# Early load of the first expert item, a new SBUF overlay for the expert phase, and the first chunk's modulation shared between two engines

A Trainium2 kernel in raw Bass, reviewed for correctness before it was run.

## The reference

~~~python
import numpy as np
import jax
import jax.numpy as jnp
def _softmax(x, axis=-1):
    return jax.nn.softmax(x, axis=axis)
def _gelu(x):
    return jax.nn.gelu(x, approximate=True)
def _silu(x):
    return jax.nn.silu(x)
def _sigmoid(x):
    return jax.nn.sigmoid(x)
def _layernorm(x, axis=-1, eps=1e-05):
    m = jnp.mean(x, axis=axis, keepdims=True)
    v = jnp.var(x, axis=axis, keepdims=True)
    return (x - m) / jnp.sqrt(v + eps)
def _scatter_add(tgt, idx, src, axis=0):
    return tgt.at[idx].add(src)
def _segment_sum(src, seg, n):
    return jax.ops.segment_sum(src, seg, n)
kernel_name = 'mk_cond_seq_d1_seqx_r4_0dc797'
def setup_inputs(seed: int=0):
    np.random.seed(seed)
    _w = jnp.asarray
    def _rec_inputs():
        import jax
        import jax.numpy as jnp
        _rk = jax.random.key(seed)
        x = 1.648e-05 + 1 * jax.random.normal(jax.random.fold_in(_rk, 1), (32, 64, 288), jnp.float32)
        _lenS = 64 - jax.random.randint(jax.random.fold_in(_rk, 7), (32,), 0, max(1, 64 // 4) + 1, jnp.int32)
        _lenS2 = 64 - jax.random.randint(jax.random.fold_in(_rk, 8), (32,), 0, max(1, 64 // 4) + 1, jnp.int32)
        cond_1152 = 0.00914911 + 1.00357 * jax.random.normal(jax.random.fold_in(_rk, 11), (32, 288), jnp.float32)
        return (x, cond_1152)
    x, cond_1152 = _rec_inputs()
    def _L0_cond_setup():
        import jax, jax.numpy as jnp
        import numpy as np
        NUM_HEADS = 16
        NUM_EXPERTS = 4
        TOP_K = 2
        LN_EPS = 1e-06
        def _ln(h):
            mu = jnp.mean(h, axis=-1, keepdims=True)
            var = jnp.var(h, axis=-1, keepdims=True)
            return (h - mu) * jax.lax.rsqrt(var + LN_EPS)
        def _modulate(h, shift, scale):
            return h * (1.0 + scale[:, None, :]) + shift[:, None, :]
        key = jax.random.key(seed)
        ks = jax.random.split(key, 12)
        B, N, C = (8, 256, 288)
        H = 4 * C
        E = NUM_EXPERTS
        s = 0.02
        return {'x': jax.random.normal(ks[0], (B, N, C), jnp.float32), 'c': jax.random.normal(ks[1], (B, C), jnp.float32), 'w_adaln': jax.random.normal(ks[2], (C, 6 * C), jnp.float32) * s, 'b_adaln': jnp.zeros((6 * C,), jnp.float32), 'w_qkv': jax.random.normal(ks[3], (C, 3 * C), jnp.float32) * s, 'b_qkv': jnp.zeros((3 * C,), jnp.float32), 'w_proj': jax.random.normal(ks[4], (C, C), jnp.float32) * s, 'b_proj': jnp.zeros((C,), jnp.float32), 'w_gate': jax.random.normal(ks[5], (C, E), jnp.float32) * s, 'w1': jax.random.normal(ks[6], (E, C, H), jnp.float32) * s, 'b1': jnp.zeros((E, H), jnp.float32), 'w2': jax.random.normal(ks[7], (E, H, C), jnp.float32) * s, 'b2': jnp.zeros((E, C), jnp.float32)}
    _L0_cond_all = _L0_cond_setup()
    _L0_cond_in = {k: v for k, v in _L0_cond_all.items() if k in ('w_adaln', 'b_adaln', 'w_qkv', 'b_qkv', 'w_proj', 'b_proj', 'w_gate', 'w1', 'b1', 'w2', 'b2')}
    del _L0_cond_all
    return {'x': x, 'cond_1152': cond_1152, 'L0_cond_w_adaln': _L0_cond_in['w_adaln'], 'L0_cond_b_adaln': _L0_cond_in['b_adaln'], 'L0_cond_w_qkv': _L0_cond_in['w_qkv'], 'L0_cond_b_qkv': _L0_cond_in['b_qkv'], 'L0_cond_w_proj': _L0_cond_in['w_proj'], 'L0_cond_b_proj': _L0_cond_in['b_proj'], 'L0_cond_w_gate': _L0_cond_in['w_gate'], 'L0_cond_w1': _L0_cond_in['w1'], 'L0_cond_b1': _L0_cond_in['b1'], 'L0_cond_w2': _L0_cond_in['w2'], 'L0_cond_b2': _L0_cond_in['b2']}
def reference(x, cond_1152, L0_cond_w_adaln, L0_cond_b_adaln, L0_cond_w_qkv, L0_cond_b_qkv, L0_cond_w_proj, L0_cond_b_proj, L0_cond_w_gate, L0_cond_w1, L0_cond_b1, L0_cond_w2, L0_cond_b2):
    import jax
    import jax.numpy as jnp
    def _L0_cond_ref(x, c, w_adaln, b_adaln, w_qkv, b_qkv, w_proj, b_proj, w_gate, w1, b1, w2, b2):
        import jax, jax.numpy as jnp
        import numpy as np
        NUM_HEADS = 16
        NUM_EXPERTS = 4
        TOP_K = 2
        LN_EPS = 1e-06
        def _ln(h):
            mu = jnp.mean(h, axis=-1, keepdims=True)
            var = jnp.var(h, axis=-1, keepdims=True)
            return (h - mu) * jax.lax.rsqrt(var + LN_EPS)
        def _modulate(h, shift, scale):
            return h * (1.0 + scale[:, None, :]) + shift[:, None, :]
        B, N, C = x.shape
        nh = NUM_HEADS
        hd = C // nh
        mod = jax.nn.silu(c) @ w_adaln + b_adaln
        sh_msa, sc_msa, g_msa, sh_mlp, sc_mlp, g_mlp = jnp.split(mod, 6, axis=-1)
        h = _modulate(_ln(x), sh_msa, sc_msa)
        qkv = (h @ w_qkv + b_qkv).reshape(B, N, 3, nh, hd).transpose(2, 0, 3, 1, 4)
        q, k, v = (qkv[0], qkv[1], qkv[2])
        attn = jax.nn.softmax(jnp.einsum('bhqd,bhkd->bhqk', q, k) * hd ** (-0.5), axis=-1)
        o = jnp.einsum('bhqk,bhkd->bhqd', attn, v).transpose(0, 2, 1, 3).reshape(B, N, C)
        o = o @ w_proj + b_proj
        x = x + g_msa[:, None, :] * o
        xn = _modulate(_ln(x), sh_mlp, sc_mlp)
        xf = xn.reshape(-1, C)
        gate_logits = xf @ w_gate
        topk_logits, topk_idx = jax.lax.top_k(gate_logits, TOP_K)
        gates = jax.nn.softmax(topk_logits, axis=-1)
        cw = jnp.sum(jax.nn.one_hot(topk_idx, NUM_EXPERTS, dtype=xf.dtype) * gates[..., None], axis=1)
        hmid = jax.nn.gelu(jnp.einsum('tc,ech->eth', xf, w1) + b1[:, None, :], approximate=True)
        eo = jnp.einsum('eth,ehc->etc', hmid, w2) + b2[:, None, :]
        moe = jnp.einsum('te,etc->tc', cw, eo).reshape(B, N, C)
        return x + g_mlp[:, None, :] * moe
    x = _L0_cond_ref(x, cond_1152, L0_cond_w_adaln, L0_cond_b_adaln, L0_cond_w_qkv, L0_cond_b_qkv, L0_cond_w_proj, L0_cond_b_proj, L0_cond_w_gate, L0_cond_w1, L0_cond_b1, L0_cond_w2, L0_cond_b2)
    return x
_drawn_inputs = setup_inputs
def setup_inputs(seed=0):
    import zlib
    import numpy as np
    out = dict(_drawn_inputs(seed))
    spreads = {'L0_cond_b_adaln': (0.0, 0.425),
     'L0_cond_b_qkv': (0.0, 0.8),
     'L0_cond_b_proj': (0.0, 0.344),
     'L0_cond_b1': (0.0, 0.8),
     'L0_cond_b2': (0.0, 0.505)}
    factors = {'L0_cond_w_qkv': 7.832,
     'L0_cond_w_proj': 5.242,
     'L0_cond_w_gate': 2.843,
     'L0_cond_w1': 2.678}
    for name, (base, spread) in spreads.items():
        noise = np.random.default_rng([zlib.crc32(name.encode()), seed]).standard_normal(out[name].shape)
        drawn = base * np.exp(spread * noise) if base else spread * noise
        out[name] = jnp.asarray(drawn.astype(out[name].dtype))
    for name, factor in factors.items():
        out[name] = (out[name] * factor).astype(out[name].dtype)
    return out
~~~

## The kernel before

This version passed the check below.

Parts that the change does not touch are left out, as marked.

~~~python
from contextlib import ExitStack
import concourse.bass as bass
from concourse import mybir
FP32 = mybir.dt.float32
FP32R = mybir.dt.float32r
I32 = mybir.dt.int32
BF16 = mybir.dt.bfloat16
ALU = mybir.AluOpType
ACT = mybir.ActivationFunctionType
AX = mybir.AxisListType
P = 128
PAIRS = [(0, 0), (0, 3), (3, 0), (1, 1), (1, 4), (4, 1), (2, 2)]
REST, LO = 2, 3
def adaln_moe_kernel(nc, x, cond, w_ada, b_ada, w_qkv, b_qkv, w_proj, b_proj, w_gate, w1, b1, w2, b2, out):
    B, N, C = x.shape
    E, _, H = w1.shape
    NH = 16
    HD = C // NH
    T = B * N
    NT = T // P
    TPC = 4
    NC = NT // TPC
    CT = TPC * P
    BPC = CT // N
    KF = C // P
    CR = C - KF * P
    KT = KF + 1
    REP = P // CR
    CX = KT * P
    HG = NH // 4
    HW = 32
    VW = HD + 1
    HJ = H // P
    SCALE = float(HD) ** -0.5
    EPS = 1e-6
    MODN = 6 * C // 4
    IT = 2
    IR = IT * P
    ITEMS = T // IR
    TOP = 2
    MOST = TOP * ITEMS + E - 1
    ALL_ITEMS = MOST + ITEMS + 1
    REGION = T + 2 * IR
    XW = CX + 2 * E
    FT = 2
    POOL_J = 3
    SLOTS = 4
    FAR = 2.0 ** 15
    assert E * REGION < FAR
    SH_A, SC_A, G_A, SH_M, SC_M, G_M = (k * C for k in range(6))
    x_v = x.rearrange("b n c -> (b n) c").rearrange("(i p) c -> p i c", p=P)
    out_v = out.rearrange("b n c -> (b n) c").rearrange("(i p) c -> p i c", p=P)
    SEQS = P // N
    mods_dram = nc.dram_tensor("mods_scratch", [B, 6 * C], FP32, kind="Internal").ap()
    rows_dram = nc.dram_tensor("rows_scratch", [E * REGION, XW], FP32, kind="Internal").ap()
    res_dram = nc.dram_tensor("results_scratch", [TOP * T + IR, C], FP32, kind="Internal").ap()
# ... lines 57 to 59 left out
    with ctx:
        def sb(name, shape, dt=FP32, scope=ctx):
            return scope.enter_context(nc.sbuf_tensor(name, shape, dt))
        def sem(name):
            return ctx.enter_context(nc.semaphore(name))
        ps = ctx.enter_context(nc.psum_tensor("ps", [P, 8, 512], FP32))
# ... lines 66 to 115 left out
        i_n = sb("i_n", [P, E])
        i_tri = sb("i_tri", [P, E, E])
        i_before = sb("i_before", [P, E])
        i_skip = sb("i_skip", [P, E])
        i_number = sb("i_number", [P, ALL_ITEMS])
        i_from = sb("i_from", [P, ALL_ITEMS, E - 1])
        i_row = sb("i_row", [P, ALL_ITEMS])
        per_expert = sb("per_expert", [P, 3, E], I32)
        item_row = sb("item_row", [P, ALL_ITEMS], I32)
        sa = ExitStack()
        wqk = sb("wqk", [P, 5, 2 * NH, HW], FP32R, sa)
        wv = sb("wv", [P, 5, C], FP32R, sa)
        wp = sb("wp", [P, 5, C], FP32R, sa)
        wg = sb("wg", [P, KT, E], FP32, sa)
        bqk = sb("bqk", [P, 2, HG], FP32, sa)
        bv_b = sb("bv_b", [P, C], FP32, sa)
        bp_b = sb("bp_b", [P, C], FP32, sa)
        stats = sb("stats", [P, NT, 6], FP32, sa)
        mv = sb("mv", [P, NT, 2], FP32, sa)
        rstd = sb("rstd", [P, NT], FP32, sa)
        mv2 = sb("mv2", [P, 2, 2], FP32, sa)
        stats2 = sb("stats2", [P, 2, 6], FP32, sa)
        rstd2 = sb("rstd2", [P, 2], FP32, sa)
        mods1 = sb("mods1", [P, TPC, 2, C], FP32, sa)
        mods2 = sb("mods2", [P, TPC, 3, C], FP32, sa)
        y1 = sb("y1", [P, TPC, CX], FP32, sa)
        y2 = sb("y2", [P, TPC, XW], FP32, sa)
        yT = sb("yT", [P, 2, KT, P], FP32, sa)
        h1 = sb("h1", [P, 5, CT], FP32R, sa)
        va = sb("va", [P, TPC, NH, SEQS, VW], FP32, sa)
        mpad = sb("mpad", [P, HG, P], FP32, sa)
        rden = sb("rden", [N, 2, NH // 2, SEQS], FP32, sa)
        o_sb = sb("o_sb", [P, 2, CX], FP32, sa)
        ox = sb("ox", [P, 2, 5, P], FP32R, sa)
        pj = sb("pj", [P, 2, C], FP32, sa)
        assert 9 * C + KT * B <= TPC * 3 * C
        mods2_flat = mods2[:].rearrange("p i k c -> p (i k c)")
        mod_sb = mods2_flat[0:B, 0:6 * C]
        c_sb = mods2_flat[0:B, 6 * C:9 * C].rearrange("b (k c) -> b k c", c=C)
        sT = mods2_flat[:, 9 * C:9 * C + KT * B].rearrange("p (k b) -> p k b", b=B)
        kTb = sb("kTb", [P, HG, CT], BF16, sa)
        sa.close()
        w1s.append(sb("w1s_1", [P, 5, HJ, P], FP32R))
        w2s.append(sb("w2s_1", [P, 2, HJ, C], FP32R))
        xr = sb("xr", [P, IT, XW])
        xT = sb("xT", [P, 5, IR], FP32R)
        h32 = sb("h32", [P, 2, IR])
        hs = sb("hs", [P, 2, HJ, IR], FP32R)
        next_w = sb("next_w", [P, IT, 2 * E])
        item_w = sb("item_w", [P, IT])
        item_to = sb("item_to", [P, IT], I32)
        y_add = sb("y_add", [P, IT, C])
        y_out = sb("y_out", [P, IT, C])
        gm = sb("gm", [P, NT, C])
        res = sb("res", [P, SLOTS, FT, C])
        ld_c, ld_ada, ld_x, ld_qkv, ld_wp = map(sem, ("ld_c", "ld_ada", "ld_x", "ld_qkv", "ld_wp"))
        ld_bqk, ld_small, ld_b1, ld_w1, ld_w2 = map(sem, ("ld_bqk", "ld_small", "ld_b1", "ld_w1", "ld_w2"))
        ld_mods1, ld_mods2, ld_b2, mods_out, stored = map(
            sem, ("ld_mods1", "ld_mods2", "ld_b2", "mods_out", "stored"))
        ld_rows, pads_out, scattered = sem("ld_rows"), sem("pads_out"), sem("scattered")
        rows_out, rows_sent, results_sent = sem("rows_out"), sem("rows_sent"), sem("results_sent")
        ld_res = [sem(f"ld_res{k}") for k in range(SLOTS)]
        ld_low, low_gated, low_added = sem("ld_low"), sem("low_gated"), sem("low_added")
        ld_gm, ld_x0 = sem("ld_gm"), sem("ld_x0")
        router_chain = sem("router_chain")
        pool_chain, ident_ready, bias_set, consts_ready, pads_ready = map(
            sem, ("pool_chain", "ident_ready", "bias_set", "consts_ready", "pads_ready"))
        wqk_ready, wv_ready, wp_ready, bqk_ready = map(sem, ("wqk_ready", "wv_ready", "wp_ready", "bqk_ready"))
        e_ready, s_ready, sT_done, sT_ready, mod_done, mod_ready = map(
            sem, ("e_ready", "s_ready", "sT_done", "sT_ready", "mod_done", "mod_ready"))
        var1_ready, rstd1_ready = sem("var1_ready"), sem("rstd1_ready")
        dve_chain, passed = sem("dve_chain"), sem("passed")
        y1_norm, y1_ready, t1_done, h1_hi, h1_ready = map(sem, ("y1_norm", "y1_ready", "t1_done", "h1_hi", "h1_ready"))
        qk_done, qk_read, kTb_ready, qTb_ready, kblk_zero, kblk_ready, v_done, v_ready = map(sem, ("qk_done", "qk_read", "kTb_ready", "qTb_ready", "kblk_zero", "kblk_ready", "v_done", "v_ready"))
        mx_done, red_done, mt_done, add_done, st_done = map(
            sem, ("mx_done", "red_done", "mt_done", "add_done", "st_done"))
        exp_done, pv_done, o_ready = map(sem, ("exp_done", "pv_done", "o_ready"))
        ot_done, ox_hi, ox_ready, pj_done, pj_read, x2_ready = map(
            sem, ("ot_done", "ox_hi", "ox_ready", "pj_done", "pj_read", "x2_ready"))
        var2_ready, rstd2_ready, y2_norm, y2_ready, t2_done, yT_ready = map(
            sem, ("var2_ready", "rstd2_ready", "y2_norm", "y2_ready", "t2_done", "yT_ready"))
        lg_done, lg_ready, rmax_ready, rexp_ready, sel_ready, rt_done, rt_read, route_ready, items_ready = map(
# ... lines 198 to 215 left out
        def load_split(eng, dst, w, s):
            eng.dma_start(dst[:, 0:KF, :], w[0:KF * P, :].rearrange("(k p) n -> p k n", p=P)).then_inc(s, 16)
            for r in range(REP):
                eng.dma_start(dst[CR * r:CR * (r + 1), KF, :], rows_rep(w)).then_inc(s, 16)
        SPLIT_LD = 16 * (REP + 1)
        def rep_last(ap, n):
            return ap[:, KF * P:C].unsqueeze(1).broadcast_to([ap.shape[0], n, CR])
        def order(more):
# ... lines 224 to 253 left out
        ROWS_OUT = 16 * TOP * TPC
# ... lines 255 to 257 left out
        def over_items(eng, e, item, *between):
            eng.wait_ge(items_ready, 1)
            items = eng.value_load(per_expert[0:1, 0, bass.ds(e, 1)], min_val=0, max_val=ITEMS)
            first = eng.value_load(per_expert[0:1, 1, bass.ds(e, 1)], min_val=0, max_val=MOST)
# ... lines 262 to 269 left out
        def _(sp):
            sp.dma_start(c_sb[:, 0, :], cond).then_inc(ld_c, 16)
            sp.dma_start(x_sb[:, 0:TPC, :], x_v[:, 0:TPC, :]).then_inc(ld_x0, 16)
            sp.dma_start(w_ada_sb[:, 0:KF, :],
                         w_ada[0:KF * P, :].rearrange("(k p) n -> p k n", p=P)).then_inc(ld_ada, 16)
            sp.dma_start(w_ada_sb[0:CR, KF, :], rows_rep(w_ada)).then_inc(ld_ada, 16)
            sp.dma_start(w_ada_sb[CR:CR + 1, KF, :], b_ada.unsqueeze(0)).then_inc(ld_ada, 16)
            for c in range(1, NC):
                sp.dma_start(x_sb[:, TPC * c:TPC * (c + 1), :],
# ... lines 279 to 292 left out
            with sp.Fori(0, NC - 1) as c:
                sp.wait_ge(x2_ready, upto(TPC * c))
                sp.wait_ge(y2_ready, upto(TPC * c))
                spread(mods2, c, G_A, 3, ld_mods2)
                sp.wait_ge(y1_ready, upto(TPC * c + TPC))
                spread(mods1, c + 1, SH_A, 2, ld_mods1)
            sp.wait_ge(y2_ready, upto(NT - TPC))
            sp.wait_ge(x2_ready, upto(NT - TPC))
            spread(mods2, NC - 1, G_A, 3, ld_mods2)
            sp.wait_ge(mx_done, upto(NT))
            load_split(sp, w1_raw, w1[0], ld_w1)
            sp.wait_ge(pv_done, upto(NT))
            sp.dma_start(w2_raw[:], w2[0].rearrange("(p j) c -> p j c", j=HJ)).then_inc(ld_w2, 16)
            sp.wait_ge(items_ready, 1)
            end = [sp.value_load(per_expert[0:1, 2, e:e + 1], min_val=REGION * e, max_val=REGION * e + T)
                   for e in range(E)]
            def load_rows(n):
                row = sp.value_load(item_row[0:1, bass.ds(n, 1)], min_val=0, max_val=E * REGION - IR)
                sp.dma_start(xr[:], rows_dram[bass.ds(row, IR), :].rearrange("(i p) c -> p i c", p=P)
                             ).then_inc(ld_rows, 16)
            sp.wait_ge(rows_sent, upto(NC))
            with sp.If(end[0] >= IR):
                load_rows(0)
            for e in range(E):
                for n in range(2 if e == E - 1 else 1):
                    sp.dma_start(rows_dram[bass.ds(end[e] + IR * n, IR), :].rearrange("(p j) c -> p j c", j=IT),
                                 pad_rows[:]).then_inc(pads_out, 16)
            with sp.If(end[0] < 2 * IR):
                sp.wait_ge(pads_out, 16 * (E + 1))
            with sp.If(end[0] < IR):
                load_rows(0)
            def item(n):
                wait_apart(sp, t_done, upto(IT * n + IT))
                wait_apart(sp, next_kept, upto(n + 1))
                load_rows(n + 1)
# ... lines 328 to 353 left out
            def load_results(k):
                sp.dma_start(res[:, k % SLOTS], res_v[:, 1, FT * k:FT * (k + 1), :]).then_inc(ld_res[k % SLOTS], 16)
            for k in range(SLOTS):
                load_results(k)
            for k in range(NT // FT):
                sp.wait_ge(res_ready, k + 1)
                sp.dma_start(out_v[:, FT * k:FT * (k + 1), :],
                             x_sb[:, FT * k:FT * (k + 1), :]).then_inc(stored, 16)
                if k + SLOTS < NT // FT:
                    load_results(k + SLOTS)
            sp.wait_ge(stored, 16 * (NT // FT))
        @block.gpsimd
        def _(pool):
# ... lines 367 to 383 left out
            nc.gpsimd.memset(ones[:], 1.0).then_inc(consts_ready, 1)
            nc.gpsimd.memset(before[:], 1.0).then_inc(router_chain, 1)
            nc.gpsimd.memset(pad_rows[:], 0.0).then_inc(router_chain, 1)
            pool.wait_ge(router_chain, 2)
            nc.gpsimd.affine_select(out=before[:], in_=before[:], compare_op=ALU.is_gt, fill=0.0, base=0,
                                    pattern=[[1, P]], channel_multiplier=-1).then_inc(consts_ready, 1)
            nc.gpsimd.iota(pad_rows[:, :, CX + E:XW].bitcast(I32), pattern=[[1, IT], [0, E]], base=TOP * T,
                           channel_multiplier=IT).then_inc(consts_ready, 1)
            nc.gpsimd.iota(token_i[:], pattern=[[P, NT]], base=0, channel_multiplier=1).then_inc(consts_ready, 1)
            nc.gpsimd.iota(first_i[:], pattern=[[REGION, E], [IR, ITEMS]], base=0,
                           channel_multiplier=0).then_inc(consts_ready, 1)
            nc.gpsimd.iota(number_i[:], pattern=[[1, ALL_ITEMS]], base=0, channel_multiplier=0).then_inc(consts_ready, 1)
            def rstd1(tiles, n, links):
                pool.wait_ge(var1_ready, n)
                nc.gpsimd.tensor_scalar(rstd[:, tiles], mv[:, tiles, 1], EPS, None, ALU.add).then_inc(pool_chain, 1)
                pool.wait_ge(pool_chain, links)
                nc.gpsimd.tensor_tensor(rstd[:, tiles], rstd[:, tiles], minus_half[:, tiles],
                                        ALU.pow).then_inc(rstd1_ready, 1)
            def modulate1(c, links):
                pool.wait_ge(ld_mods1, 16 * SEQS * c + 16 * SEQS)
                for i in range(TPC):
                    y = y1[:, i, 0:C]
                    pool.wait_ge(y1_norm, upto(TPC * c + i + 1))
                    nc.gpsimd.tensor_tensor(y, y, mods1[:, i, 1, :], ALU.mult).then_inc(pool_chain, 1)
                    pool.wait_ge(pool_chain, links + 2 * i + 1)
                    nc.gpsimd.tensor_tensor(y1[:, i, C:CX].rearrange("p (r n) -> p r n", n=CR),
                                            rep_last(y, REP - 1), rep_last(mods1[:, i, 0, :], REP - 1),
                                            ALU.add).then_inc(pool_chain, 1)
                    pool.wait_ge(pool_chain, links + 2 * i + 2)
                    nc.gpsimd.tensor_tensor(y, y, mods1[:, i, 0, :], ALU.add).then_inc(y1_ready, 1)
            def tile_norm(t, c, links):
                wait_apart(pool, var2_ready, upto(TPC * c + t + 1))
                nc.gpsimd.tensor_scalar(rstd2[:, t % 2:t % 2 + 1], mv2[:, t % 2, 1:2], EPS, None,
                                        ALU.add).then_inc(pool_chain, 1)
                pool.wait_ge(pool_chain, links)
                nc.gpsimd.tensor_tensor(rstd2[:, t % 2:t % 2 + 1], rstd2[:, t % 2:t % 2 + 1], minus_half[:, 0:1],
                                        ALU.pow).then_inc(rstd2_ready, 1)
                pool.wait_ge(y2_norm, upto(TPC * c + t + 1))
                y = y2[:, t, 0:C]
                nc.gpsimd.tensor_tensor(y, y, mods2[:, t, 2, :], ALU.mult).then_inc(pool_chain, 1)
                pool.wait_ge(pool_chain, links + 1)
                nc.gpsimd.tensor_tensor(y2[:, t, C:CX].rearrange("p (r n) -> p r n", n=CR),
                                        rep_last(y, REP - 1), rep_last(mods2[:, t, 1, :], REP - 1),
                                        ALU.add).then_inc(pool_chain, 1)
                pool.wait_ge(pool_chain, links + 2)
                nc.gpsimd.tensor_tensor(y, y, mods2[:, t, 1, :], ALU.add).then_inc(y2_ready, 1)
            def chunk(c, more):
                links = BEFORE + LINKS * c
                pool.wait_ge(ld_mods2, 16 * SEQS * c + 16 * SEQS)
                if more:
                    modulate1(c + 1, links)
# ... lines 435 to 442 left out
                pool.sem_inc(rows_sent, 1)
            def send_rows(h, c):
                wait_apart(pool, route_ready, upto(2 * c + h + 1))
                for i in (2 * h, 2 * h + 1):
                    for choice in range(TOP):
                        nc.gpsimd.indirect_dma_start(
                            rows_dram, bass.IndirectOffsetOnAxis(ap=places[:, choice, i, 0:1], axis=0), y2[:, i, :],
                            None).then_inc(rows_out, 16)
            LINKS = 5 * TPC
            BEFORE = 5 + 2 * TPC
            rstd1(slice(0, TPC), 1, 4)
            modulate1(0, 4)
            for weight_split in (wqk_ready, wv_ready, wp_ready):
                pool.wait_ge(weight_split, 1)
            nc.gpsimd.memset(kblk[:], 0.0).then_inc(kblk_zero, 1)
            rstd1(slice(TPC, NT), 2, BEFORE)
            with pool.Fori(0, NC - 1) as c:
                chunk(c, True)
            chunk(NC - 1, False)
            def item(n):
                wait_apart(pool, y_ready, upto(n + 1))
                for i in range(IT):
                    nc.gpsimd.indirect_dma_start(
                        res_dram, bass.IndirectOffsetOnAxis(ap=item_to[:, i:i + 1], axis=0), y_out[:, i, :],
                        None).then_inc(scattered, 16)
                wait_apart(pool, scattered, 16 * IT * n + 16 * IT)
                pool.sem_inc(results_sent, 1)
            w1_in = w1_raw[:].rearrange("p k (q j) -> p k j q", j=HJ)
# ... lines 471 to 483 left out
            def add_low(c):
                if c == 0:
                    pool.wait_ge(ld_low, 16)
                    pool.wait_ge(ld_gm, 16 * SEQS)
                tiles = slice(TPC * c, TPC * (c + 1))
                nc.gpsimd.tensor_tensor(res_low[:, tiles], res_low[:, tiles], gm[:, tiles], ALU.mult).then_inc(low_gated, 1)
                pool.wait_ge(low_gated, c + 1)
                nc.gpsimd.tensor_tensor(x_sb[:, tiles], x_sb[:, tiles], res_low[:, tiles], ALU.add).then_inc(low_added, 1)
            with pool.Fori(0, E // 2 - 1) as e:
                expert(2 * e, 0)
# ... lines 494 to 497 left out
        def _(act):
# ... lines 499 to 509 left out
            act.dma_start(wg[:, 0:KF, :], w_gate[0:KF * P, :].rearrange("(k p) n -> p k n", p=P)).then_inc(ld_small, 16)
            act.dma_start(wg[0:CR, KF, :], rows_rep(w_gate)).then_inc(ld_small, 16)
            load_split(act, wp_raw, w_proj, ld_wp)
            for e in range(E):
# ... lines 514 to 519 left out
            def job(name, c, bank):
                kind, i = name
                if kind == "T1":
                    act.wait_ge(t1_done, upto(TPC * c + i + 1))
                    hi_of_tile(h1[:, 0:KT, P * i:P * (i + 1)], bank).then_inc(h1_hi, 1)
                elif kind == "QK":
                    qk, g = (1, i) if i < HG else (0, i - HG)
# ... lines 527 to 580 left out
            def prepare(n):
                for i in range(IT):
                    wait_apart(act, t_done, upto(IT * n + i + 1))
                    copy(xT[:, 0:KT, P * i:P * (i + 1)],
                         ps[:, 6 + i, 0:KT * P].rearrange("p (k t) -> p k t", t=P)).then_inc(xT_hi, 1)
            def expert(e, q):
# ... lines 587 to 594 left out
                def next_w1(first):
                    with act.If(e < E - 1):
                        wait_apart(act, s2_done, upto(IT * first))
                        w1_hi(e + 1, 1 - q)
                def next_w2(first):
                    with act.If(e < E - 1):
                        w2_hi(e + 1, 1 - q)
                over_items(act, e, item, next_w1, next_w2)
            act.wait_ge(ld_b1, 16)
            w1_hi(0, 0)
            w2_hi(0, 0)
            act.wait_ge(items_ready, 1)
            act.wait_ge(rows_sent, upto(NC))
            prepare(0)
            with act.Fori(0, E // 2) as e:
                expert(2 * e, 0)
                expert(2 * e + 1, 1)
        @block.vector
        def _(dve):
            V = nc.vector
            chain = [0, 0]
            def link(ins, base=0):
                chain[0] += 1
                ins.then_inc(dve_chain, 1)
                dve.wait_ge(dve_chain, base + chain[0])
            def split_weight(dst, raw, s):
# ... lines 621 to 628 left out
                last.then_inc(s, 1)
            V.memset(sT[CR:CR + 1, KF, :], 1.0).then_inc(ident_ready, 1)
            dve.wait_ge(e_ready, 1)
            link(V.tensor_scalar(c_sb[:, 1, :], c_sb[:, 1, :], 1.0, None, ALU.add))
            link(V.reciprocal(c_sb[:, 2, :], c_sb[:, 1, :]))
            V.tensor_tensor(c_sb[:, 2, :], c_sb[:, 2, :], c_sb[:, 0, :], ALU.mult).then_inc(s_ready, 1)
            dve.wait_ge(sT_done, 1)
            V.tensor_copy(sT[:, 0:KF, :], ps[:, 0, 0:KF * B].rearrange("p (k b) -> p k b", b=B))
            V.tensor_copy(sT[0:CR, KF, :], ps[0:CR, 0, KF * B:KT * B]).then_inc(sT_ready, 1)
            def stats1(tiles):
                for t in tiles:
                    last = V.bn_stats(stats[:, t, :], x_sb[:, t, :])
# ... lines 641 to 644 left out
            def modulation(half):
# ... lines 646 to 649 left out
                scale = mod_sb[:, (SC_A, SC_M)[half]:(SC_A, SC_M)[half] + C]
                V.tensor_scalar(scale, scale, 1.0, None, ALU.add).then_inc(mod_ready, 1)
            dve.wait_ge(ld_x0, 16)
            stats1(range(TPC))
# ... lines 654 to 659 left out
            dve.wait_ge(ld_bqk, 8 * 16)
            V.tensor_scalar(bqk[:, 0, :], bqk[:, 0, :], SCALE, None, ALU.mult).then_inc(bqk_ready, 1)
            def rest_of_start():
                dve.wait_ge(ld_wp, SPLIT_LD)
                split_weight(lambda s: wp[:, s, :], lambda k: wp_raw[:, k, :], wp_ready)
                modulation(1)
                dve.wait_ge(ld_x, 16 * (NC - 1))
                stats1(range(TPC, NT))
                dve.wait_ge(ld_small, 4 * 16)
# ... lines 669 to 681 left out
            def norm1(c):
                dve.wait_ge(t1_done, upto(TPC * c))
                for i in range(TPC):
                    V.tensor_scalar(y1[:, i, 0:C], x_tile(c, i),
                                    mv[:, bass.ds(TPC * c + i, 1), 0:1].rearrange("p a b -> p (a b)"),
                                    rstd[:, bass.ds(TPC * c + i, 1)], ALU.subtract, ALU.mult).then_inc(y1_norm, 1)
            def lo_of_tile(dst, src):
                V.tensor_tensor(dst[:, LO:LO + KF], src[:, 0:KF], dst[:, 0:KF], ALU.subtract)
# ... lines 690 to 719 left out
            def job(name, c, bank, base):
# ... lines 721 to 746 left out
                elif kind == "PJ":
                    dve.wait_ge(pj_done, n)
                    V.tensor_tensor(pj[:, i % 2, :], ps[:, bank, 0:C], bp_b[:], ALU.add).then_inc(pj_read, 1)
                elif kind == "LG":
                    dve.wait_ge(lg_done, n)
# ... lines 752 to 754 left out
            def residual(i, c, base):
                n = upto(TPC * c + i + 1)
                dve.wait_ge(ld_mods2, 16 * SEQS * c + 16 * SEQS)
                dve.wait_ge(pj_read, n)
                link(V.tensor_tensor(pj[:, i % 2, :], pj[:, i % 2, :], mods2[:, i, 0, :], ALU.mult), base)
                V.tensor_tensor(x_tile(c, i), x_tile(c, i), pj[:, i % 2, :], ALU.add).then_inc(x2_ready, 1)
                wait_apart(dve, x2_ready, n)
                link(V.bn_stats(stats2[:, i % 2, :], x_tile(c, i)), base)
# ... lines 763 to 782 left out
            def route(h, c, bank, base):
# ... lines 784 to 789 left out
                link(V.tensor_tensor(r_exp[:], r_exp[:], r_sel[:], ALU.mult), base)
                V.tensor_tensor(count[:], count[:], ps[:, bank, 2 * E:3 * E], ALU.add).then_inc(rt_read, 1)
                V.tensor_reduce(r_sum[:], r_exp[:], AX.X, ALU.add)
                V.scalar_tensor_tensor(r_masked[:, 0], r_pos[:], -FAR, r_sel[:], ALU.add, ALU.mult)
# ... lines 794 to 803 left out
                V.scalar_tensor_tensor(y2[:, 2 * h:2 * h + 2, CX + E:XW].bitcast(I32), r_pos[:], float(T),
                                       token[:, bass.ds(TPC * c + 2 * h, 2)].unsqueeze(2).broadcast_to([P, 2, E]),
                                       ALU.mult, ALU.add).then_inc(route_ready, 1)
            def chunk(c, more, base):
                if more:
# ... lines 809 to 816 left out
                    elif what == "residual":
                        residual(name, c, base)
                    elif what == "norm":
                        norm2(name, c)
                    elif what == "select":
                        select(name, c, base)
                    elif what == "job" and not (name[0] == "QK" and name[1] >= HG):
                        job(name, k, bank, base)
            norm1(0)
            for name, c, bank in first_jobs():
                if name == ("QK", 0):
                    rest_of_start()
                    dve.wait_ge(kblk_zero, 1)
                if not (name[0] == "QK" and name[1] >= HG):
                    job(name, c, bank, 0)
            neg_max(0, 0)
            add_max(0, 0)
            dve.wait_ge(rstd1_ready, 2)
            LINKS = 4 * TPC + 2 * 8
            before = chain[0]
            with dve.Fori(0, NC - 1) as c:
                chunk(c, True, LINKS * c)
                assert chain[0] - before == LINKS, chain[0] - before
            chain[0] = before + LINKS * (NC - 1)
            chunk(NC - 1, False, 0)
            link(V.tensor_tensor(i_in[:], i_first[:], count[:].unsqueeze(2).broadcast_to([P, E, ITEMS]), ALU.is_lt))
            link(V.tensor_reduce(i_n[:], i_in[:], AX.X, ALU.add))
            V.tensor_scalar(i_skip[:], i_n[:], -float(IR), float(REGION), ALU.mult, ALU.add)
            link(V.tensor_tensor(i_tri[:], tri[:], i_n[:].unsqueeze(1).broadcast_to([P, E, E]), ALU.mult))
            link(V.tensor_reduce(i_before[:], i_tri[:], AX.X, ALU.add))
            link(V.tensor_tensor(i_from[:], i_number[:].unsqueeze(2).broadcast_to([P, ALL_ITEMS, E - 1]),
                                 i_before[:, 1:E].unsqueeze(1).broadcast_to([P, ALL_ITEMS, E - 1]), ALU.is_ge))
            link(V.tensor_tensor(i_from[:], i_from[:], i_skip[:, 0:E - 1].unsqueeze(1).broadcast_to(
                [P, ALL_ITEMS, E - 1]), ALU.mult))
# ... lines 851 to 866 left out
            def prepare(n):
                for i in range(IT):
                    dve.wait_ge(xT_hi, upto(IT * n + i + 1))
                    lo_of_tile(xT[:, :, P * i:P * (i + 1)],
                               ps[:, 6 + i, 0:KT * P].rearrange("p (k t) -> p k t", t=P)).then_inc(xT_ready, 1)
            def keep_next(n):
                wait_apart(dve, ld_rows, 16 * n + 16)
                V.tensor_copy(next_w[:], xr[:, :, CX:XW]).then_inc(next_kept, 1)
            def expert(e, q):
                def item(n):
                    dve.wait_ge(s2_done, upto(IT * n))
                    for j in range(HJ):
                        dve.wait_ge(gelu_done, upto(HJ * n + j + 1))
# ... lines 880 to 886 left out
                    V.tensor_copy(item_to[:], next_w[:, :, bass.ds(E + e, 1)].rearrange(
                        "p i a -> p (i a)").bitcast(I32)).then_inc(w_kept, 1)
                    wait_apart(dve, w_kept, upto(n + 1))
                    keep_next(n + 1)
                    prepare(n + 1)
                    for i in range(IT):
                        dve.wait_ge(s2_done, upto(IT * n + i + 1))
                        V.tensor_tensor(y_add[:, i, :], ps[:, 4 + i, 0:C],
                                        b2_b[:, bass.ds(e, 1), :].rearrange("p a c -> p (a c)"), ALU.add
                                        ).then_inc(y_read, 1)
                    wait_apart(dve, y_read, upto(IT * n + IT))
                    for i in range(IT):
                        ins = V.tensor_scalar(y_out[:, i, :], y_add[:, i, :], item_w[:, i:i + 1], None, ALU.mult)
# ... lines 900 to 908 left out
            w1_lo(0, 0)
            dve.wait_ge(w1hi, upto(KT))
            for r in (1, 3):
                rr = slice(CR * r, CR * (r + 1))
                V.tensor_tensor(w1s[0][rr, REST], w1_in[rr, KF], w1s[0][rr, REST], ALU.subtract).then_inc(w1_rest, 1)
            dve.wait_ge(w2hi, upto(1))
            V.tensor_tensor(w2s[0][:, 1, :POOL_J], w2_raw[:, :POOL_J], w2s[0][:, 0, :POOL_J],
                            ALU.subtract).then_inc(w2_ready, 1)
            w2_lo(0, 0)
            dve.wait_ge(rows_sent, upto(NC))
            keep_next(0)
            prepare(0)
            dve.wait_ge(ld_b2, 16 * E)
            with dve.Fori(0, E // 2) as e:
                expert(2 * e, 0)
                expert(2 * e + 1, 1)
            dve.wait_ge(low_added, NC)
            for k in range(NT // FT):
                tiles = slice(FT * k, FT * (k + 1))
                dve.wait_ge(ld_res[k % SLOTS], 16 * (k // SLOTS + 1))
                link(V.tensor_tensor(res[:, k % SLOTS], res[:, k % SLOTS], gm[:, tiles], ALU.mult))
                V.tensor_tensor(x_sb[:, tiles, :], x_sb[:, tiles, :], res[:, k % SLOTS], ALU.add).then_inc(res_ready, 1)
        @block.tensor
        def _(pe):
            M = nc.tensor.matmul
# ... lines 934 to 958 left out
                kind, i = name
                reader, per_chunk = {"T1": (h1_ready, TPC), "QK": (qk_read, 2 * HG), "V": (v_ready, TPC),
                                     "OT": (ox_ready, TPC), "PJ": (pj_read, TPC), "T2": (yT_ready, TPC),
                                     "LG": (lg_ready, TPC), "RT": (rt_read, 2)}[kind]
                pe.wait_ge(reader, upto(per_chunk * c + i + 1))
            def job(name, c, bank):
                kind, i = name
                n = upto(TPC * c + i + 1)
                if kind == "T1":
                    pe.wait_ge(y1_ready, n)
                    transpose_tile(y1[:, i, :], bank).then_inc(t1_done, 1)
                elif kind == "QK":
                    if i == 0:
                        pe.wait_ge(h1_ready, upto(TPC * c + TPC))
                    g, first_head = i % HG, (NH if i < HG else 0)
                    heads = slice(first_head + 4 * g, first_head + 4 * (g + 1))
                    split_matmul(ps[:, bank, :], lambda a: wqk[:, a, heads, :].rearrange("p h w -> p (h w)"),
                                 lambda b: h1[:, b, :]).then_inc(qk_done, 1)
                elif kind == "V":
# ... lines 978 to 986 left out
                elif kind == "T2":
                    pe.wait_ge(y2_ready, n)
                    transpose_tile(y2[:, i, :], bank).then_inc(t2_done, 1)
                elif kind == "LG":
                    pe.wait_ge(yT_ready, n)
# ... lines 992 to 1082 left out
            def prepare(n):
                wait_apart(pe, ld_rows, 16 * n + 16)
                pe.wait_ge(xT_ready, upto(IT * n))
                for i in range(IT):
                    transpose_tile(xr[:, i, :], 6 + i).then_inc(t_done, 1)
            def expert(e, q):
                def item(n):
                    pe.wait_ge(xT_ready, upto(IT * n + IT))
                    for j in range(HJ):
                        pe.wait_ge(gelu_done, upto(HJ * n + max(j // 2 * 2 - 6, 0)))
                        split_matmul(unit_slot(j), lambda a: w1s[q][:, a, j, :],
                                     lambda b: xT[:, b, :]).then_inc(s1_done, 1)
                    prepare(n + 1)
                    pe.wait_ge(w2_ready, upto(2 * e + 2))
                    pe.wait_ge(y_read, upto(IT * n))
                    for i in range(IT):
                        rows = slice(P * i, P * (i + 1))
                        for j in range(HJ):
                            if i == 0:
                                pe.wait_ge(h_ready, upto(HJ * n + j + 1))
                            for k, (a, b) in enumerate(((0, 0), (0, 1), (1, 0))):
                                last = M(ps[:, 4 + i, 0:C], hs[:, a, j, rows], w2s[q][:, b, j, :],
                                         start=(j == 0 and k == 0), stop=(j == HJ - 1 and k == 2))
                        last.then_inc(s2_done, 1)
                pe.wait_ge(w1_ready, upto(e + 1))
                pe.wait_ge(w1_rest, upto(2 * e + 2))
                over_items(pe, e, item)
            pe.wait_ge(items_ready, 1)
            prepare(0)
            with pe.Fori(0, E // 2) as e:
                expert(2 * e, 0)
                expert(2 * e + 1, 1)
_INS = ["x", "cond_1152", "L0_cond_w_adaln", "L0_cond_b_adaln", "L0_cond_w_qkv", "L0_cond_b_qkv", "L0_cond_w_proj",
        "L0_cond_b_proj", "L0_cond_w_gate", "L0_cond_w1", "L0_cond_b1", "L0_cond_w2", "L0_cond_b2"]
def kernel(**inputs):
    import numpy as _np
    import concourse.bacc as _bacc
# ... lines 1120 to 1123 left out
    for name in _INS:
        a = _np.ascontiguousarray(inputs[name])
        arrays[f"in_{name}_dram"] = a
        args.append(nc.dram_tensor(f"in_{name}_dram", a.shape, _mybir.dt.from_np(a.dtype), kind="ExternalInput").ap())
    out = nc.dram_tensor("out_dram", inputs["x"].shape, _mybir.dt.float32, kind="ExternalOutput").ap()
# ... lines 1129 to 1132 left out
~~~

## The change

The change shortens two serial stretches. Expert 0's first 256 rows are fetched as soon as three chunks of routing have filled them, so transposing and splitting the first item no longer waits for the last chunk's scatters. For this, `y2`, `mods1` and `y1` move to the front of the attention scope, and `res`, `xr`, `xT` and `next_w` are laid over them. At the start, DVE modulates tiles 2 and 3 of chunk 0 while Pool does tiles 0 and 1.

~~~diff
--- before.py
+++ after.py
@@ -121,9 +121,13 @@
         i_from = sb("i_from", [P, ALL_ITEMS, E - 1])
         i_row = sb("i_row", [P, ALL_ITEMS])
         per_expert = sb("per_expert", [P, 3, E], I32)
         item_row = sb("item_row", [P, ALL_ITEMS], I32)
+        early = sb("early", [P, 1], I32)
         sa = ExitStack()
+        y2 = sb("y2", [P, TPC, XW], FP32, sa)
+        mods1 = sb("mods1", [P, TPC, 2, C], FP32, sa)
+        y1 = sb("y1", [P, TPC, CX], FP32, sa)
         wqk = sb("wqk", [P, 5, 2 * NH, HW], FP32R, sa)
         wv = sb("wv", [P, 5, C], FP32R, sa)
         wp = sb("wp", [P, 5, C], FP32R, sa)
         wg = sb("wg", [P, KT, E], FP32, sa)
@@ -135,12 +139,9 @@
         rstd = sb("rstd", [P, NT], FP32, sa)
         mv2 = sb("mv2", [P, 2, 2], FP32, sa)
         stats2 = sb("stats2", [P, 2, 6], FP32, sa)
         rstd2 = sb("rstd2", [P, 2], FP32, sa)
-        mods1 = sb("mods1", [P, TPC, 2, C], FP32, sa)
         mods2 = sb("mods2", [P, TPC, 3, C], FP32, sa)
-        y1 = sb("y1", [P, TPC, CX], FP32, sa)
-        y2 = sb("y2", [P, TPC, XW], FP32, sa)
         yT = sb("yT", [P, 2, KT, P], FP32, sa)
         h1 = sb("h1", [P, 5, CT], FP32R, sa)
         va = sb("va", [P, TPC, NH, SEQS, VW], FP32, sa)
         mpad = sb("mpad", [P, HG, P], FP32, sa)
@@ -154,21 +155,23 @@
         c_sb = mods2_flat[0:B, 6 * C:9 * C].rearrange("b (k c) -> b k c", c=C)
         sT = mods2_flat[:, 9 * C:9 * C + KT * B].rearrange("p (k b) -> p k b", b=B)
         kTb = sb("kTb", [P, HG, CT], BF16, sa)
         sa.close()
+        res = sb("res", [P, SLOTS, FT, C])
+        xr = sb("xr", [P, IT, XW])
+        xT = sb("xT", [P, 5, IR], FP32R)
+        next_w = sb("next_w", [P, IT, 2 * E])
+        assert XW <= SLOTS * FT * C // TPC and SLOTS * FT * C + IT * XW + 5 * IR + 2 * IT * E <= \
+            TPC * (XW + 2 * C + CX)
         w1s.append(sb("w1s_1", [P, 5, HJ, P], FP32R))
         w2s.append(sb("w2s_1", [P, 2, HJ, C], FP32R))
-        xr = sb("xr", [P, IT, XW])
-        xT = sb("xT", [P, 5, IR], FP32R)
         h32 = sb("h32", [P, 2, IR])
         hs = sb("hs", [P, 2, HJ, IR], FP32R)
-        next_w = sb("next_w", [P, IT, 2 * E])
         item_w = sb("item_w", [P, IT])
         item_to = sb("item_to", [P, IT], I32)
         y_add = sb("y_add", [P, IT, C])
         y_out = sb("y_out", [P, IT, C])
         gm = sb("gm", [P, NT, C])
-        res = sb("res", [P, SLOTS, FT, C])
         ld_c, ld_ada, ld_x, ld_qkv, ld_wp = map(sem, ("ld_c", "ld_ada", "ld_x", "ld_qkv", "ld_wp"))
         ld_bqk, ld_small, ld_b1, ld_w1, ld_w2 = map(sem, ("ld_bqk", "ld_small", "ld_b1", "ld_w1", "ld_w2"))
         ld_mods1, ld_mods2, ld_b2, mods_out, stored = map(
             sem, ("ld_mods1", "ld_mods2", "ld_b2", "mods_out", "stored"))
@@ -176,17 +179,17 @@
         rows_out, rows_sent, results_sent = sem("rows_out"), sem("rows_sent"), sem("results_sent")
         ld_res = [sem(f"ld_res{k}") for k in range(SLOTS)]
         ld_low, low_gated, low_added = sem("ld_low"), sem("low_gated"), sem("low_added")
         ld_gm, ld_x0 = sem("ld_gm"), sem("ld_x0")
-        router_chain = sem("router_chain")
+        router_chain, early_ready = sem("router_chain"), sem("early_ready")
         pool_chain, ident_ready, bias_set, consts_ready, pads_ready = map(
             sem, ("pool_chain", "ident_ready", "bias_set", "consts_ready", "pads_ready"))
         wqk_ready, wv_ready, wp_ready, bqk_ready = map(sem, ("wqk_ready", "wv_ready", "wp_ready", "bqk_ready"))
         e_ready, s_ready, sT_done, sT_ready, mod_done, mod_ready = map(
             sem, ("e_ready", "s_ready", "sT_done", "sT_ready", "mod_done", "mod_ready"))
         var1_ready, rstd1_ready = sem("var1_ready"), sem("rstd1_ready")
         dve_chain, passed = sem("dve_chain"), sem("passed")
-        y1_norm, y1_ready, t1_done, h1_hi, h1_ready = map(sem, ("y1_norm", "y1_ready", "t1_done", "h1_hi", "h1_ready"))
+        y1_norm, y1_ready, y1_other, t1_done, h1_hi, h1_ready = map(sem, ("y1_norm", "y1_ready", "y1_other", "t1_done", "h1_hi", "h1_ready"))
         qk_done, qk_read, kTb_ready, qTb_ready, kblk_zero, kblk_ready, v_done, v_ready = map(sem, ("qk_done", "qk_read", "kTb_ready", "qTb_ready", "kblk_zero", "kblk_ready", "v_done", "v_ready"))
         mx_done, red_done, mt_done, add_done, st_done = map(
             sem, ("mx_done", "red_done", "mt_done", "add_done", "st_done"))
         exp_done, pv_done, o_ready = map(sem, ("exp_done", "pv_done", "o_ready"))
@@ -298,8 +301,14 @@
                 spread(mods1, c + 1, SH_A, 2, ld_mods1)
             sp.wait_ge(y2_ready, upto(NT - TPC))
             sp.wait_ge(x2_ready, upto(NT - TPC))
             spread(mods2, NC - 1, G_A, 3, ld_mods2)
+            sp.wait_ge(early_ready, 1)
+            n_early = sp.value_load(early[0:1, 0:1], min_val=0, max_val=T)
+            sp.wait_ge(rows_sent, upto(NC - 1))
+            sp.wait_ge(t1_done, upto(NT))
+            with sp.If(n_early >= IR):
+                sp.dma_start(xr[:], rows_dram[0:IR, :].rearrange("(i p) c -> p i c", p=P)).then_inc(ld_rows, 16)
             sp.wait_ge(mx_done, upto(NT))
             load_split(sp, w1_raw, w1[0], ld_w1)
             sp.wait_ge(pv_done, upto(NT))
             sp.dma_start(w2_raw[:], w2[0].rearrange("(p j) c -> p j c", j=HJ)).then_inc(ld_w2, 16)
@@ -310,10 +319,11 @@
                 row = sp.value_load(item_row[0:1, bass.ds(n, 1)], min_val=0, max_val=E * REGION - IR)
                 sp.dma_start(xr[:], rows_dram[bass.ds(row, IR), :].rearrange("(i p) c -> p i c", p=P)
                              ).then_inc(ld_rows, 16)
             sp.wait_ge(rows_sent, upto(NC))
-            with sp.If(end[0] >= IR):
-                load_rows(0)
+            with sp.If(n_early < IR):
+                with sp.If(end[0] >= IR):
+                    load_rows(0)
             for e in range(E):
                 for n in range(2 if e == E - 1 else 1):
                     sp.dma_start(rows_dram[bass.ds(end[e] + IR * n, IR), :].rearrange("(p j) c -> p j c", j=IT),
                                  pad_rows[:]).then_inc(pads_out, 16)
@@ -398,11 +408,11 @@
                 nc.gpsimd.tensor_scalar(rstd[:, tiles], mv[:, tiles, 1], EPS, None, ALU.add).then_inc(pool_chain, 1)
                 pool.wait_ge(pool_chain, links)
                 nc.gpsimd.tensor_tensor(rstd[:, tiles], rstd[:, tiles], minus_half[:, tiles],
                                         ALU.pow).then_inc(rstd1_ready, 1)
-            def modulate1(c, links):
+            def modulate1(c, links, tiles=range(TPC)):
                 pool.wait_ge(ld_mods1, 16 * SEQS * c + 16 * SEQS)
-                for i in range(TPC):
+                for i in tiles:
                     y = y1[:, i, 0:C]
                     pool.wait_ge(y1_norm, upto(TPC * c + i + 1))
                     nc.gpsimd.tensor_tensor(y, y, mods1[:, i, 1, :], ALU.mult).then_inc(pool_chain, 1)
                     pool.wait_ge(pool_chain, links + 2 * i + 1)
@@ -448,11 +458,13 @@
                         nc.gpsimd.indirect_dma_start(
                             rows_dram, bass.IndirectOffsetOnAxis(ap=places[:, choice, i, 0:1], axis=0), y2[:, i, :],
                             None).then_inc(rows_out, 16)
             LINKS = 5 * TPC
-            BEFORE = 5 + 2 * TPC
+            BEFORE = 5 + TPC
             rstd1(slice(0, TPC), 1, 4)
-            modulate1(0, 4)
+            modulate1(0, 4, range(TPC // 2))
+            pool.wait_ge(y1_other, TPC // 2)
+            pool.sem_inc(y1_ready, TPC // 2)
             for weight_split in (wqk_ready, wv_ready, wp_ready):
                 pool.wait_ge(weight_split, 1)
             nc.gpsimd.memset(kblk[:], 0.0).then_inc(kblk_zero, 1)
             rstd1(slice(TPC, NT), 2, BEFORE)
@@ -602,10 +614,8 @@
                 over_items(act, e, item, next_w1, next_w2)
             act.wait_ge(ld_b1, 16)
             w1_hi(0, 0)
             w2_hi(0, 0)
-            act.wait_ge(items_ready, 1)
-            act.wait_ge(rows_sent, upto(NC))
             prepare(0)
             with act.Fori(0, E // 2) as e:
                 expert(2 * e, 0)
                 expert(2 * e + 1, 1)
@@ -822,8 +832,16 @@
                         select(name, c, base)
                     elif what == "job" and not (name[0] == "QK" and name[1] >= HG):
                         job(name, k, bank, base)
             norm1(0)
+            dve.wait_ge(ld_mods1, 16 * SEQS)
+            for i in range(TPC // 2, TPC):
+                y = y1[:, i, 0:C]
+                dve.wait_ge(y1_norm, upto(i + 1))
+                link(V.tensor_tensor(y, y, mods1[:, i, 1, :], ALU.mult))
+                link(V.tensor_tensor(y1[:, i, C:CX].rearrange("p (r n) -> p r n", n=CR), rep_last(y, REP - 1),
+                                     rep_last(mods1[:, i, 0, :], REP - 1), ALU.add))
+                V.tensor_tensor(y, y, mods1[:, i, 0, :], ALU.add).then_inc(y1_other, 1)
             for name, c, bank in first_jobs():
                 if name == ("QK", 0):
                     rest_of_start()
                     dve.wait_ge(kblk_zero, 1)
@@ -837,8 +855,9 @@
             with dve.Fori(0, NC - 1) as c:
                 chunk(c, True, LINKS * c)
                 assert chain[0] - before == LINKS, chain[0] - before
             chain[0] = before + LINKS * (NC - 1)
+            V.tensor_copy(early[:], count[:, 0:1]).then_inc(early_ready, 1)
             chunk(NC - 1, False, 0)
             link(V.tensor_tensor(i_in[:], i_first[:], count[:].unsqueeze(2).broadcast_to([P, E, ITEMS]), ALU.is_lt))
             link(V.tensor_reduce(i_n[:], i_in[:], AX.X, ALU.add))
             V.tensor_scalar(i_skip[:], i_n[:], -float(IR), float(REGION), ALU.mult, ALU.add)
@@ -914,9 +933,8 @@
             dve.wait_ge(w2hi, upto(1))
             V.tensor_tensor(w2s[0][:, 1, :POOL_J], w2_raw[:, :POOL_J], w2s[0][:, 0, :POOL_J],
                             ALU.subtract).then_inc(w2_ready, 1)
             w2_lo(0, 0)
-            dve.wait_ge(rows_sent, upto(NC))
             keep_next(0)
             prepare(0)
             dve.wait_ge(ld_b2, 16 * E)
             with dve.Fori(0, E // 2) as e:
@@ -964,9 +982,12 @@
             def job(name, c, bank):
                 kind, i = name
                 n = upto(TPC * c + i + 1)
                 if kind == "T1":
-                    pe.wait_ge(y1_ready, n)
+                    if isinstance(c, int) and c == 0 and i >= TPC // 2:
+                        pe.wait_ge(y1_other, i - TPC // 2 + 1)
+                    else:
+                        pe.wait_ge(y1_ready, n)
                     transpose_tile(y1[:, i, :], bank).then_inc(t1_done, 1)
                 elif kind == "QK":
                     if i == 0:
                         pe.wait_ge(h1_ready, upto(TPC * c + TPC))
@@ -1106,9 +1127,8 @@
                         last.then_inc(s2_done, 1)
                 pe.wait_ge(w1_ready, upto(e + 1))
                 pe.wait_ge(w1_rest, upto(2 * e + 2))
                 over_items(pe, e, item)
-            pe.wait_ge(items_ready, 1)
             prepare(0)
             with pe.Fori(0, E // 2) as e:
                 expert(2 * e, 0)
                 expert(2 * e + 1, 1)
~~~

## The check

The check is the build for the chip, then a run in the instruction-level simulator with its race detector on. The run must end, and the outputs must be finite and agree with the reference within bounds. The ways it can end:

A. it passes
B. a data race: two accesses to the same memory (SBUF, PSUM or DRAM) that nothing orders, a PSUM bank conflict among them
C. a semaphore race: a wait that different increments can meet, or an increment or clear that is not ordered with a wait and can change what the wait sees
D. deadlock or hang: instructions wait on each other for ever, whether the build finds the cycle, the simulator stops, or the run times out
E. NaN or inf turns up in an output or on the way
F. wrong values: finite, but they differ from the reference by more than the check allows
G. a read of memory that was never written or still holds another tile's data, or an access out of bounds
H. the build refuses the kernel: no space, an operand or instruction that the hardware rules do not allow, or a check of the builder such as low-precision accumulation
I. the chip stops the program with an error

## The review, before the run

**SBUF overlay (floats per partition).** The old tensors are `y2` 0–1568, `mods1` 1568–3872 and `y1` 3872–5408. The new ones are `res` 0–2304, `xr` 2304–3088, `xT` 3088–4368 and `next_w` 4368–4384, so the assert holds with 4384 ≤ 5408.
- `xr` lies only over `mods1`. SP waits `t1_done, upto(NT)`, which follows the last `y1_ready` and so the last read of `mods1`. Safe.
- `xT` and `next_w` lie over `mods1` and `y1`. Both are written after `ld_rows`, and so after all T1 transposes. Safe.
- `y2` lies only under `res`, which SP loads after `rows_sent, upto(NC)`. Dropping that wait on ACT and DVE therefore exposes no scatter source.
- `w1s_1`, `w2s_1`, `h32`, `hs`, `y_add` and `y_out` lie over `wqk`, `mods2`, `h1`, `va` and others. Their writers stand behind `items_ready` in `over_items`.
- `gm` now lies over `o_sb`, `ox` and `pj`. Its load is not shown. SP's visible code before `items_ready` does not contain it.

**Early rows.** `early` copies `count[:, 0:1]` after the loop over chunks 0–2. Later links in `route` cover the write to `count`, the same reliance as the old read for `i_in`. With `n_early >= 256` and `rows_sent` at 3, rows 0–255 have landed, and chunk 3 scatters expert 0 only to later rows. The detector must see indirect writes by their actual rows. `add_low` suggests that low results are already read beside later scatters. Exactly one `load_rows(0)` runs: `n_early >= IR` implies `end[0] >= IR`, and the other paths are nested or exclusive.

**Counts.**
- Pool chain: 4, plus 2×2 from `modulate1`, plus 1 gives 9 = `5 + TPC`. Each chunk in the loop still adds 20.
- DVE: four new links come before `before = chain[0]`, so the loop's assert is unaffected.
- `y1_ready`: 1 + 1 + 2 = 4, so later counts hold.

**Deadlock.** DVE needs `ld_mods1` where its T1 work needed it already. SP's new waits need only chunk 2 finished and T1 of chunk 3; `mods2` for chunk 3 is issued before them. No cycle found.

**Doubt 1: the forwarded increment.** Pool issues tile 1's last add with `.then_inc(y1_ready, 1)`, then `pool.wait_ge(y1_other, TPC // 2)` and `pool.sem_inc(y1_ready, TPC // 2)`. `y1_other` covers DVE only. The Trainium skill's PSUM page says that semaphore ops run on the sequencer, which waits only for dispatch of earlier engine instructions.

If DVE finishes first, `y1_ready` can go from 1 to 3 while tile 1's add is in flight. PE's T1(1) wait for 2 is then met by the wrong increment. Pool has six adds or multiplies here and DVE ten lighter ops, so the order is not settled by timing. It is harmless only if the simulator keeps `sem_inc` behind Pool's earlier completions. No line closes this. Waiting for `y1_ready` at 2 first would.

**Doubt 2: PSUM banks 6 and 7.** PE's `prepare(0)` writes `6 + i`. It used to follow `items_ready`, both directly and through SP's load. Now `ld_rows` can reach 16 during chunk 3, so nothing shown orders these transposes after DVE's last `route` read of the RT bank. If RT(1) of chunk 3 sits in bank 6 or 7, that is a bank race. The bank table and the end of PE's attention phase are hidden. The author removed the wait knowingly, which favours other banks or an existing wait.

**Numerics.** DVE does the same three operations in the same order as Pool. The dtypes match, and the cast of `count` to int32 is exact.

**Space and build.** Totals in both scopes are unchanged apart from `early`. The attention scope stays the larger, about 27.6k floats against 26.2k.

The least trusted place is the `sem_inc` on `y1_ready`, then `prepare(0)` on PE. Both turn on things not visible, the detector's model of sequencer increments and the bank table.

Chances: A 0.40, B 0.23, C 0.27, D 0.02, E 0.01, F 0.03, G 0.02, H 0.01, I 0.01.

Forecast: A

## The result

The version failed with a semaphore race.

~~~text
SemaphoreRace: PE (I-4551) waits for semaphore $152 y1_ready >= 3, which can be met by Pool (I-767) (incremented it to 3) and also by Pool (I-769) (incremented it to 5): on hardware the wait may pass after either.
~~~

## The repair

A later version passed the same check. Against the failing version:

~~~diff
--- before.py
+++ after.py
@@ -457,18 +457,19 @@
                     for choice in range(TOP):
                         nc.gpsimd.indirect_dma_start(
                             rows_dram, bass.IndirectOffsetOnAxis(ap=places[:, choice, i, 0:1], axis=0), y2[:, i, :],
                             None).then_inc(rows_out, 16)
             LINKS = 5 * TPC
             BEFORE = 5 + TPC
             rstd1(slice(0, TPC), 1, 4)
             modulate1(0, 4, range(TPC // 2))
             pool.wait_ge(y1_other, TPC // 2)
+            pool.wait_ge(t1_done, upto(TPC // 2))
             pool.sem_inc(y1_ready, TPC // 2)
             for weight_split in (wqk_ready, wv_ready, wp_ready):
                 pool.wait_ge(weight_split, 1)
             nc.gpsimd.memset(kblk[:], 0.0).then_inc(kblk_zero, 1)
             rstd1(slice(TPC, NT), 2, BEFORE)
             with pool.Fori(0, NC - 1) as c:
                 chunk(c, True)
             chunk(NC - 1, False)
             def item(n):
~~~

## Why

**The lines.** Pool's start-up runs `modulate1(0, 4, range(TPC // 2))`. It ends tiles 0 and 1 each with an add carrying `.then_inc(y1_ready, 1)`. Two new lines follow: `pool.wait_ge(y1_other, TPC // 2)` and `pool.sem_inc(y1_ready, TPC // 2)`. The `sem_inc` folds DVE's tiles 2 and 3 into the count that SP and the later T1 jobs use.

**The arithmetic.** The message shows `y1_ready` going to 3 by I-767 and to 5 by I-769. A step of 2 from 3 to 5 is the `sem_inc`, since `TPC // 2` is 2. The increment to 3 just before it is the last add of tile 1. The count therefore stands at 1 before the two adds, and `upto(n)` gives n + 1. That is inferred from the numbers, because the definition of `upto` is left out. The wait for 3 is then `upto(2)`, the T1 job of chunk 0, tile 1, which takes the branch `pe.wait_ge(y1_ready, n)`.

**The order of events.** Two things are needed before the `sem_inc` runs: Pool reaches it in program order, and DVE has counted `y1_other` to 2. Neither says that tile 1's add has completed. Suppose that only tile 0's add has completed and the count is 2. The `sem_inc` then makes it 4, and PE's wait for 3 passes while tile 1's add is still writing `y1[:, 1, 0:C]`. So the same wait can be met by the add, which means the tile is ready, or by the `sem_inc`, which says nothing about it.

In the simulated run the add came first, as the values 3 and 5 show. No line shown forces that order, and the message says that on hardware the wait may pass after either.

The total is sound. The count reaches 5 only when both adds and the `sem_inc` have happened, so SP's wait for four tiles before it reloads `mods1` means what it should. The ambiguity is at a threshold inside the sum, the 3 that the message names.

**The repair.** One line, `pool.wait_ge(t1_done, upto(TPC // 2))`, is put before the `sem_inc`. PE increments `t1_done` once per T1 job, and the jobs of tiles 0 and 1 each follow their own wait on `y1_ready`. When `t1_done` shows two transposes done, PE's waits for tiles 0 and 1 have already passed. They can only have been met by Pool's adds, because the `sem_inc` had not been issued.

This is a cure: the two increments can no longer both meet the wait, and PE cannot read tile 1 early. It closes no cycle. PE's first two T1 jobs wait for Pool's adds, which stand earlier in Pool's code, and tiles 2 and 3 wait on `y1_other`. The later version's pass agrees.

The repair shown has no other line. The SBUF overlay, the early load of `xr`, the dropped waits on `items_ready` and `rows_sent`, and `BEFORE = 5 + TPC` stayed as they were and passed the same check.

**Not settled.** Making Pool wait for `y1_ready` at `upto(TPC // 2)` before the `sem_inc` would also put tile 1's add before it. Whether the checker would accept that, with PE's wait still unordered against the later increment, is not run.

## On a chip

It could do harm on a chip. The Trainium skill's PSUM page says that semaphore operations run on the sequencer, which waits for earlier engine instructions only to be dispatched, so the `sem_inc` could let PE transpose tile 1 of `y1` before Pool's shift has been added, giving wrong values without an error. How often the timing would allow this is not shown.

## The review in hindsight

The review found the fault in Doubt 1, with the right lines, the right PE job and the right mechanism, and then forecast A at 0.40 against C at 0.27.

The weak step is the weight left on a condition: "It is harmless only if the simulator keeps `sem_inc` behind Pool's earlier completions." It made the result depend on how the simulator would time or order the sequencer. The check asks whether a wait can be met by different increments. In the run the add did come first, and the version failed all the same.

The review had written "No line closes this" and "the order is not settled by timing". Taken together with the check's wording for C, those two sentences already pointed to C. "`y1_ready`: 1 + 1 + 2 = 4, so later counts hold" was true of the total, but did not bear on the intermediate wait.

Doubt 2, on the PSUM banks, did not come true: the later version kept `prepare(0)` as it was and passed.

## What to carry to other kernels

When work is divided between two engines and one of them adds the other's share to a shared counter with a standalone `sem_inc`, test every intermediate wait on that counter as well as the final sum. For each wait, ask whether the bulk increment could arrive before the increment that the wait was written for. A harmless order in the simulated run is no defence. One way out is to hold the bulk increment until every consumer has passed the thresholds that are meant to be met without it, as the wait on `t1_done` does here for PE; check that those consumers do not themselves need the bulk increment first.
